# A change to a kernel

A Trainium2 kernel in raw Bass for eight cores. Each change is traced through the code before it is run; then its result is given, and at the end why.

## The inputs

From the reference program:

~~~python
kernel_name = 'mk_perceiver_d1_seqx_r4_b9b533'
~~~

The reference program's inputs, by name, type and shape, before any split over the cores:

~~~text
x: float32 [64, 32, 1024]
ctx_4096: float32 [64, 257, 1024]
L0_xattn_Wq_d: float32 [1024, 128]
L0_xattn_W_qk: float32 [128, 1024]
L0_xattn_Wkv_d: float32 [1024, 64]
L0_xattn_Wv_u: float32 [64, 1024]
L0_attn_w_down: float32 [128, 1024]
L0_attn_b_down: float32 [128]
L0_attn_w_up: float32 [1024, 128]
L0_attn_b_up: float32 [1024]
L0_attn_gate1: float32 []
L0_attn_hy_in_w: float32 [552, 128]
L0_attn_hy_conv_w: float32 [288, 1, 7]
L0_attn_hy_conv_b: float32 [288]
L0_attn_hy_dt_bias: float32 [4]
L0_attn_hy_A_log: float32 [4]
L0_attn_hy_D: float32 [4]
L0_attn_hy_fcD_w: float32 [4, 256]
L0_attn_hy_norm_w: float32 [256]
L0_attn_hy_out_w: float32 [128, 256]
L0_ffn_A: float32 [4, 16, 1024]
L0_ffn_B: float32 [4, 1024, 16]
L0_ffn_Wr: float32 [4, 1024]
~~~

## The kernel

This version passes the check below. Parts that the changes do not touch are left out, as marked.

~~~python
import numpy as np
import concourse.bass as bass
import concourse.mybir as mybir
from contextlib import ExitStack
F32 = mybir.dt.float32
ACT = mybir.ActivationFunctionType
ALU = mybir.AluOpType
AX = mybir.AxisListType
CORES = 8
P = 128
L, COLUMNS, E = 64, 32, 1024
NB = COLUMNS // CORES
TOK = L * NB
TILES = TOK // P
EC = E // P
# ... lines 16 to 20 left out
H, LQ, LKV, HD = 16, 128, 64, 64
PAIRS = L // 2
# ... lines 23 to 27 left out
SLOTS = 5
# ... lines 29 to 32 left out
DM, DIN, DST, NH, TAPS = 128, 256, 16, 4, 7
HP = DIN // NH
FT = DIN // P
GROUPS, GB = 2, 2
GT = GB * L
LAYERS = 2
# ... lines 39 to 43 left out
NMID = NE * R
# ... lines 45 to 50 left out
BUSY = {"experts": 7, "gates": 2}
QB_ZEROED, WVU_ZEROED, PADS_MADE = 2, 3, 4
WAYS = 2
CONST = {"ident": P, "segf": P, "segb": P, "reach": WAYS * L, "own": L, "tri": NE * NE}
SMALL = {"conv0": TAPS, "cbias": FT + 1, "drow": NH, "fcd": FT * NH, "normw": FT, "bdown": 1, "dtb": NH, "alog": NH, "gate": 1}
# ... lines 56 to 67 left out
def program(nc, d, out_d):
    with ExitStack() as scope:
# ... lines 70 to 81 left out
        REACH, TRI = const("reach").rearrange("p (w l) -> p w l", l=L), const("tri").rearrange("p (a b) -> p a b", b=NE)
        EPSC, MEANS, EMEANS = sb("EPSC", [P, 1]), sb("MEANS", [P, P]), sb("EMEANS", [P, P])
# ... lines 84 to 105 left out
        OWT = sb("OWT", [P, FT, DM])
        TURN = sb("TURN", [P, FT, P + NH])
        ANEG, GATE = sb("ANEG", [P, NH]), sb("GATE", [P, 4])
        HR = sb("HR", [P, TILES, NW])
        U = sb("U", [P, LAYERS + 1, NB, L])
        BM, CP = sb("BM", [DST, NB, L]), sb("CP", [DST, NB, L + 2])
        SP = sb("SP", [P, 10, GROUPS * WAYS * NH])
        DT, AD = sb("DT", [P, GROUPS, WAYS, NH]), sb("AD", [P, GROUPS, WAYS, NH])
        GD = sb("GD", [P, GROUPS, NH])
# ... lines 115 to 126 left out
        CONV, XS, SZ, DEC, GH, RS = carve((PAIRS - 4) % SLOTS, [(TOK,), (FT, TOK), (FT, TOK), (GROUPS, WAYS, NH, L), (GROUPS, WAYS, NH, L), (GROUPS, GT)])
        W, DG, GM, XT, YZ, SQ = carve((PAIRS - 3) % SLOTS, [
            (GROUPS, NH, L), (GROUPS, NH, L), (GROUPS, WAYS, L), (GROUPS, DIN), (GROUPS, FT, GT), (GROUPS, FT, GT)])
        FREE_SLOT = PAIRS % SLOTS
        WUP, WUPN, BUP = carve(FREE_SLOT, [(E,), (EC, DM), (E,)])
# ... lines 132 to 138 left out
        MID = sb("MID", [P, TILES, NOUT])
        LG = MID[:, :, NMID:NA]
        LMAX, GSUM = sb("LMAX", [P, TILES]), sb("GSUM", [P, 2, TILES])
        CMP, RANK = sb("CMP", [P, 2, TILES, NE, NE]), sb("RANK", [P, 6, TILES, NE])
        MG, MGT = sb("MG", [P, TILES, NMID]), sb("MGT", [P, P])
        def bank(name):
            return scope.enter_context(nc.psum_tensor(name, [P, 512], F32))
        CT_PS = [bank("CT_PS0"), bank("CT_PS1")]
        S_PS = [bank("S_PS0"), bank("S_PS1")]
        C_PS, PT_PS, CTX_PS, GEN_PS = bank("C_PS"), bank("PT_PS"), bank("CTX_PS"), bank("GEN_PS")
        H_PS = [CT_PS[0], S_PS[0]]
        WMEAN_PS = CT_PS[0]
        X0_PS, DT_PS, X1_PS, BC_PS, Z_PS, F_PS = C_PS, PT_PS, [S_PS[0], S_PS[1]], GEN_PS, CTX_PS, CT_PS[0]
        XT_PS = [CT_PS[1], F_PS]
        SEG_PS, Y_PS, O_PS = [DT_PS, BC_PS], [[X0_PS, X1_PS[0]], [X1_PS[1], XT_PS[0]]], [Z_PS, F_PS]
        LIN_PS = [DT_PS, BC_PS]
        LOW_PS = Z_PS
        X3_PS = [SEG_PS, Y_PS[0]]
        MID_PS, MGT_PS = Y_PS[1]
        const_loaded, small_loaded, wkv_loaded = sem("const_loaded"), sem("small_loaded"), sem("wkv_loaded")
        lasts_loaded, lasts_filled, lasts_copied, last_put = sem("lasts_loaded"), sem("lasts_filled"), sem("lasts_copied"), sem("last_put")
        x_loaded = [sem(f"x_loaded{t}") for t in range(TILES)]
        k_loaded = [[sem(f"k_loaded{s}_{n}") for n in range(PARTS)] for s in range(SLOTS)]
        piece_loaded = [sem(f"piece_loaded{n}") for n in range(PIECES)]
        query_w_loaded, value_w_loaded, down_w_loaded = sem("query_w_loaded"), sem("value_w_loaded"), sem("down_w_loaded")
        scan_w_loaded, mid_w_loaded, last_w_loaded = sem("scan_w_loaded"), sem("mid_w_loaded"), sem("last_w_loaded")
        stats_made, mv_made, var_made, rstd_made = sem("stats_made"), sem("mv_made"), sem("var_made"), sem("rstd_made")
        consts_made = sem("consts_made")
        pl_kept, plt_filled, pd_made, group_filled = sem("pl_kept"), sem("plt_filled"), sem("pd_made"), sem("group_filled")
        xn_made = sem("xn_made")
# ... lines 169 to 183 left out
        def sems(name):
            return [sem(f"{name}{g}") for g in range(GROUPS)]
        dt_filled, x0_filled, bc_filled, z_filled = sem("dt_filled"), sem("x0_filled"), sem("bc_filled"), sem("z_filled")
        sp_step, sp_exp, sp_ln, ad_made, dec_made = sem("sp_step"), sem("sp_exp"), sem("sp_ln"), sem("ad_made"), sems("dec_made")
        conv_step, bc_made, x1_made, xs_made, z_made = sem("conv_step"), sem("bc_made"), sem("x1_made"), sem("xs_made"), sem("z_made")
        gs_step, gh_made, x1_filled, xt_filled, seg_filled = sems("gs_step"), sems("gh_made"), sems("x1_filled"), sems("xt_filled"), sems("seg_filled")
        gm_filled, gm_made, gd_made, dg_made = sem("gm_filled"), sem("gm_made"), sems("gd_made"), sems("dg_made")
        xt_made, seg_exp, w_made = sems("xt_made"), sems("seg_exp"), sems("w_made")
        y_filled, yz_made, sq_made, o_filled, ms_filled = sems("y_filled"), sems("yz_made"), sems("sq_made"), sems("o_filled"), sems("ms_filled")
        ms_ln, rs_made, u_made = sems("ms_ln"), sems("rs_made"), sems("u_made")
# ... lines 194 to 199 left out
        def steps_of(version, t):
            return U[:, version, :, t * L // TILES:(t + 1) * L // TILES]
        def by_column(view):
            return view.rearrange("p (l b) -> p b l", b=NB)
        def by_step(view):
            return view.rearrange("p (b l) -> p b l", l=L)
        def decays_and_reach(g):
            return AD[:, g, :, :].unsqueeze(3).broadcast_to([P, WAYS, NH, L]), REACH.unsqueeze(2).broadcast_to([P, WAYS, NH, L])
        def sizes_and_products(g):
            return DT[:, g, :, :].unsqueeze(3).broadcast_to([P, WAYS, NH, L]), GM[:, g, :, :].unsqueeze(2).broadcast_to([P, WAYS, NH, L])
        def turned(g):
            return XT_PS[g][:, 0:FT * (P + NH)].rearrange("p (k f) -> p k f", f=P + NH)[:, :, 0:P]
        def of(g):
            return slice(GB * g, GB * (g + 1))
        def tokens(g):
            return slice(GT * g, GT * (g + 1))
        block = scope.enter_context(nc.Block())
        @block.sync
        def _(sp):
            sp.dma_start(IDENT, d["ident"]).then_inc(const_loaded, 16)
            for t in range(TILES):
                sp.dma_start(X[:, t, :], d["x"][t]).then_inc(x_loaded[t], 16)
            sp.dma_start(WQ[:, :, :], d["wq"]).then_inc(query_w_loaded, 16)
            sp.dma_start(WQK[:, :], d["wqk"]).then_inc(query_w_loaded, 16)
            sp.dma_start(WKV[:, :, :], d["wkv"]).then_inc(wkv_loaded, 16)
            def context_rows(i, first, n):
                row = 2 * KMAIN
                return d["ctx"][i][:, first * row:(first + n) * row].rearrange("p (e c n) -> p e c n", c=2, n=KMAIN)
            def load_pair(i):
                wait(sp, ct_filled, i - SLOTS + 1)
                pieces, loaded = (PARTS, k_loaded[i % SLOTS]) if i < PAIRS - 1 else (PIECES, piece_loaded)
                n = EC // pieces
                for piece in range(pieces):
                    sp.dma_start(K[:, i % SLOTS, piece * n:(piece + 1) * n, :, :], context_rows(i, piece * n, n)).then_inc(loaded[piece], 16)
            sp.dma_start(KL[:, :, :, :], d["ctxl"]).then_inc(lasts_loaded, 16)
            for i in range(PAIRS):
                load_pair(i)
                if i == SMALL_AFTER:
                    sp.dma_start(SMALLS[:, :], d["smalls"]).then_inc(small_loaded, 16)
                if i == VALUE_AFTER:
                    sp.wait_ge(consts_made, WVU_ZEROED)
                    for odd in range(2):
                        rows = slice(odd * LKV, (odd + 1) * LKV)
                        sp.dma_start(WVU[rows, odd, :], d["wvu"][rows]).then_inc(value_w_loaded, 16)
            sp.dma_start(WA[:, :, :], d["wa"]).then_inc(down_w_loaded, 16)
            sp.wait_ge(ct_filled, PAIRS - SLOTS + 1)
            sp.dma_start(WUPN[:, :, :], d["wupn"]).then_inc(mid_w_loaded, 16)
            sp.dma_start(BUPC[:, :], d["bupc"]).then_inc(mid_w_loaded, 16)
            sp.dma_start(CONSTS[:, P:], d["consts"]).then_inc(scan_w_loaded, 16)
# ... lines 249 to 255 stand in the diff
                for half, made in ((1, out_dve), (0, out_act)) if t else ((0, out_act), (1, out_dve)):
                    sp.wait_ge(made, t + 1)
                    sp.dma_start(out_d[t][:, half * HALF:(half + 1) * HALF], XN[:, t, half * HALF:(half + 1) * HALF]).then_inc(out_sent, 16)
            sp.wait_ge(out_sent, 16 * 2 * TILES)
        @block.gpsimd
        def _(pool):
            pool.memset(EPSC[:, :], EPS)
            pool.memset(PL[:, :], 0.0)
            pool.memset(MHALF[:, :], -0.5)
            pool.memset(MEANS[:, :], 1.0 / DIN)
            pool.memset(EMEANS[:, :], 1.0 / E)
            pool.memset(WN[:, :, NW:], 1.0 / E).then_inc(consts_made, 1)
# ... lines 268 to 272 left out
            def rstd(block, t):
                pool.wait_ge(mv_made, block * TILES + t + 1)
                pool.tensor_tensor(VE[:, t:t + 1], MV[:, t, 1:2], EPSC[:, :], ALU.add).then_inc(var_made, 1)
# ... lines 276 to 280 left out
            pool.memset(CP[:, :, L + 1:L + 2], 0.0).then_inc(consts_made, 1)
            def base(t):
                pool.wait_ge(xn2_made, 2 * t + 2)
                pool.tensor_tensor(X[:, t, :], X[:, t, :], XN[:, t, :], ALU.add).then_inc(base_step, 1)
            def shifts(t):
                pool.wait_ge(rstd_made, TILES + t + 1)
                pool.tensor_scalar(SHIFT[:, 0:1], RSTD[:, 1, t:t + 1], 1.0, None, ALU.add)
                pool.tensor_scalar(SHIFT[:, 1:2], MV[:, t, 0:1], RSTD[:, 1, t:t + 1], -1.0, ALU.mult, ALU.mult).then_inc(shift_made, 1)
            def weight_sums():
                n = EC // 2
                pool.wait_ge(down_w_loaded, 16)
                pool.tensor_tensor(WSUM[:, :, :], WA[:, 0:n, :], WA[:, n:, :], ALU.add).then_inc(wsum_step, 1)
                for step in range(1, WSUM_STEPS):
                    n //= 2
                    pool.wait_ge(wsum_step, step)
                    pool.tensor_tensor(WSUM[:, 0:n, :], WSUM[:, 0:n, :], WSUM[:, n:2 * n, :], ALU.add).then_inc(wsum_step, 1)
# ... lines 297 to 319 left out
            for t in range(TILES):
                pool.wait_ge(sqx_made, 2 * t + 1)
                pool.tensor_scalar(VAR[:, t, 2:3], VAR[:, t, t:t + 1], 1.0 / E, EPS, ALU.mult, ALU.add).then_inc(sum_made, 1)
                pool.wait_ge(sqx_made, 2 * t + 2)
                pool.wait_ge(sum_made, t + 1)
                pool.tensor_scalar(VE[:, t:t + 1], VAR[:, t, 1 - t:2 - t], 1.0 / E, VAR[:, t, 2:3], ALU.mult, ALU.add).then_inc(var_made, 1)
                power(2, t)
        @block.vector
        def _(dve):
# ... lines 329 to 391 left out
            def add_up(t, half, src):
                lo, hi = half * HALF, (half + 1) * HALF
                dve.wait_ge(up_filled, 2 * t + half + 1)
                V.tensor_tensor(X[:, t, lo:hi], X[:, t, lo:hi], src[:, :], ALU.add).then_inc(x_added, 1)
            def centred(half):
                part = slice(half * EC // 2, (half + 1) * EC // 2)
                dve.wait_ge(wmean_filled, 1)
                V.tensor_tensor(WN[:, part, 0:NW], WA[:, part, :], WMEAN_PS[:, 0:NW].unsqueeze(1).broadcast_to([P, EC // 2, NW]),
                                ALU.subtract).then_inc(wn_made, 1)
            def turning():
                dve.wait_ge(small_loaded, 16)
                for k in range(FT):
                    V.tensor_copy(TURN[:, k, k * NH:k * NH + P], IDENT)
                    last = V.tensor_copy(TURN[:, k, P * (1 - k):P * (1 - k) + NH], small("fcd").rearrange("p (k h) -> p k h", h=NH)[:, k, :])
# ... lines 406 to 412 stand in the diff
                dve.wait_ge(early_exp, 2)
                V.tensor_scalar(ANEG[:, :], ANEG[:, :], -1.0, None, ALU.mult)
                V.tensor_scalar(GATE[:, 2:3], GATE[:, 1:2], 1.0, None, ALU.add).then_inc(gate_step, 1)
                dve.wait_ge(gate_step, 1)
                V.reciprocal(GATE[:, 0:1], GATE[:, 2:3]).then_inc(gate_step, 1)
                dve.wait_ge(gate_step, 2)
                V.tensor_scalar(GATE[:, 2:3], GATE[:, 0:1], 1.0, None, ALU.add)
                V.tensor_scalar(GATE[:, 3:4], GATE[:, 0:1], -1.0, 1.0, ALU.mult, ALU.add).then_inc(gate_step, 1)
            for i in range(PAIRS + 2):
                if i > GROUP and (i - 1) % GROUP == 0:
                    spread_lasts((i - 2) // GROUP)
                begin, keep, end = (softmax_begin, i - 1), (keep_ctx, i - 2), (softmax_end, i - 1)
# ... lines 425 to 429 left out
                if i == 11:
                    turning()
                if i in (TILE_AT, TILE_AT + 1):
                    add_up(0, i - TILE_AT, GEN_PS)
                if i == TILE_AT + 3:
                    stats(1, 0)
                if i == TILE_AT + 4:
                    dve.wait_ge(rstd_made, TILES + 1)
                    for half in range(2):
                        normalise(1, 0, half, xn2_made)
            for half in range(2):
# ... lines 441 to 446 stand in the diff
                    dve.wait_ge(dt_filled, y + 1)
                    done = V.tensor_tensor(v.rearrange("p (b h) -> p b h", h=NH), DT_PS[:, 0:GROUPS * WAYS * NH].rearrange("p (b h) -> p b h", h=NH),
                                           small("dtb").unsqueeze(1).broadcast_to([P, GROUPS * WAYS, NH]), ALU.add)
                elif step == 3:
                    dve.wait_ge(sp_exp, y + 1)
                    done = V.tensor_scalar(diff, e, 1.0, 1.0, ALU.add, ALU.subtract)
                else:
                    dve.wait_ge(sp_step, SP_STEPS * y + step - 1)
                    if step == 2:
                        V.tensor_scalar(m, v, 0.0, None, ALU.max)
                        done = V.scalar_tensor_tensor(na, v, -1.0, v, ALU.mult, ALU.min)
                    elif step == 4:
                        V.scalar_tensor_tensor(kept, diff, 0.0, e, ALU.is_equal, ALU.mult)
                        done = V.scalar_tensor_tensor(den, diff, 0.0, diff, ALU.is_equal, ALU.add)
                    elif step == 5:
                        done = V.reciprocal(r, den)
                    elif step == 6:
                        V.tensor_tensor(kept, kept, m, ALU.add)
# ... lines 465 to 468 left out
                    else:
                        done = V.tensor_tensor(DT[:, :, :, :].rearrange("p g w h -> p (g w h)"), f, kept, ALU.add)
                done.then_inc(sp_step, 1)
            def log_decays(y):
                dve.wait_ge(sp_step, SP_STEPS * (y + 1))
                V.tensor_tensor(AD[:, :, :, :].rearrange("p g w h -> p (g w) h"), DT[:, :, :, :].rearrange("p g w h -> p (g w) h"),
                                ANEG[:, :].unsqueeze(1).broadcast_to([P, GROUPS * WAYS, NH]), ALU.mult).then_inc(ad_made, 1)
# ... lines 476 to 478 left out
            def tap(y, k):
                out = by_step(CONV[:, :])
                src = by_step(X0_PS[:, 0:TOK])
                w = small("conv0", TAPS - 1 - k)
                if k == 0:
                    dve.wait_ge(x0_filled, y + 1)
                    done = V.tensor_scalar(out, src, w, small("cbias", 0), ALU.mult, ALU.add)
                else:
                    dve.wait_ge(conv_step, TAPS * y + k)
                    done = V.scalar_tensor_tensor(out[:, :, k:], src[:, :, 0:L - k], w, out[:, :, k:], ALU.mult, ALU.add)
                done.then_inc(conv_step, 1)
            def reaching_products(y):
                dve.wait_ge(gm_filled, y + 1)
                V.tensor_tensor(GM[:, :, :, :], F_PS[:, 0:GROUPS * WAYS * L].rearrange("p (g w l) -> p g w l", w=WAYS, l=L),
                                REACH.unsqueeze(1).broadcast_to([P, GROUPS, WAYS, L]), ALU.mult).then_inc(gm_made, 1)
            def skip_factors(y, g):
                dve.wait_ge(xt_filled[g], y + 1)
                V.tensor_tensor(GD[:, g, :], XT_PS[g][:, P:P + NH], small("drow"), ALU.add).then_inc(gd_made[g], 1)
            def skip_diagonals(y, g):
                dve.wait_ge(gd_made[g], y + 1)
                V.tensor_tensor(DG[:, g, :, :], GD[:, g, :].unsqueeze(2).broadcast_to([P, NH, L]),
                                OWN.unsqueeze(1).broadcast_to([P, NH, L]), ALU.mult).then_inc(dg_made[g], 1)
            def scaled_products(y, g):
                dve.wait_ge(gm_made, y + 1)
                V.tensor_tensor(GH[:, g, :, :, :], *sizes_and_products(g), ALU.mult).then_inc(gh_made[g], 1)
# ... lines 504 to 515 stand in the diff
                dve.wait_ge(y_filled[g], y + 1)
                dve.wait_ge(z_made, y + 1)
                for b in range(GB):
                    at = slice((GB * g + b) * L, (GB * g + b + 1) * L)
                    last = V.tensor_tensor(YZ[:, g, :, b * L:(b + 1) * L], Y_PS[g][b][:, 0:FT * L].rearrange("p (k l) -> p k l", l=L), SZ[:, :, at], ALU.mult)
                last.then_inc(yz_made[g], 1)
            def output(y, g):
                dve.wait_ge(o_filled[g], y + 1)
                dve.wait_ge(rs_made[g], y + 1)
                V.tensor_tensor(U[:, y + 1, of(g), :].rearrange("p b l -> p (b l)"), O_PS[g][:, 0:GT], RS[:, g, :],
                                ALU.mult).then_inc(u_made[g], 1)
            def linear_part():
                dve.wait_ge(lin_copied, 2)
                dve.wait_ge(low_made, 1)
                V.tensor_scalar(SDEV[:, :], MV[:, :, 1], EPS, None, ALU.add).then_inc(sdev_made, 1)
                dve.wait_ge(sdev_made, 1)
                V.tensor_tensor(SDEV[:, :], SDEV[:, :], RSTD[:, 1, :], ALU.mult).then_inc(sdev_made, 1)
                dve.wait_ge(sdev_made, 2)
                V.tensor_scalar(SDEV[:, :], SDEV[:, :], 1.0, None, ALU.add).then_inc(sdev_made, 1)
                dve.wait_ge(sdev_made, 3)
                for t in range(TILES):
                    V.scalar_tensor_tensor(RA[:, t, 0:NA], HR[:, t, DM:], SDEV[:, t:t + 1], LIN[:, LIN_BIAS, 0:NA], ALU.mult, ALU.add)
                V.tensor_scalar(RA[:, :, NA], MV[:, :, 0], LIN[:, LIN_BIAS, NA:], None, ALU.add)
            for y in range(LAYERS):
                for step in range(1, SP_STEPS + 1):
                    softplus(y, step)
                    if 1 < step < SP_STEPS:
                        tap(y, step - 2)
                log_decays(y)
# ... lines 545 to 561 stand in the diff
                    linear_part()
                for g in range(GROUPS):
                    output(y, g)
                if y == 0:
                    with_bias(1)
            def mix(t):
                if t == 0:
                    dve.wait_ge(xm_made, 1)
                    for g in range(GROUPS):
                        dve.wait_ge(u_made[g], LAYERS)
                V.scalar_tensor_tensor(by_column(HF[:, t, :]), steps_of(LAYERS, t), GATE[:, 3:4], steps_of(0, t), ALU.mult, ALU.add).then_inc(hf_made, 1)
            for t in range(TILES):
                mix(t)
            dve.wait_ge(mid_filled, 1)
            V.tensor_tensor(MID[:, :, :], RA[:, :, :], MID_PS[:, 0:TILES * NOUT].rearrange("p (t n) -> p t n", t=TILES), ALU.add).then_inc(mid_made, 1)
# ... lines 577 to 582 left out
            def top_two(n):
# ... lines 584 to 591 left out
                if n == 3:
                    return V.tensor_tensor(gt, gt, eq, ALU.add)
# ... lines 594 to 596 left out
            def gates(t, n):
                if n == 1:
                    dve.wait_ge(top_step, TOP_STEPS)
                    dve.wait_ge(top_exp, t + 1)
                    return V.tensor_tensor(em[:, t, :], ex[:, t, :], keep[:, t, :], ALU.mult)
                dve.wait_ge(gates_step, (GATE_STEPS - 1) * t + n - 1)
                if n == 2:
                    return V.reduce_sum(GSUM[:, 0, t:t + 1], em[:, t, :], AX.X)
                if n == 3:
                    return V.reciprocal(GSUM[:, 1, t:t + 1], GSUM[:, 0, t:t + 1])
                if n == 4:
                    return V.tensor_scalar(gate[:, t, :], em[:, t, :], GSUM[:, 1, t:t + 1], RSTD[:, 2, t:t + 1], ALU.mult, ALU.mult)
                return V.scalar_tensor_tensor(MG[:, t, :].rearrange("p (e r) -> p e r", r=R), MID[:, t, 0:NMID].rearrange("p (e r) -> p e r", r=R), DELTA_SCALE,
                                              gate[:, t, :].unsqueeze(2).broadcast_to([P, NE, R]), ALU.mult, ALU.mult)
# ... lines 611 to 613 left out
            V.tensor_tensor(XN[:, 1, HALF:], X3_PS[1][1][:, :], X[:, 1, HALF:], ALU.add).then_inc(sum_kept, 1)
            for t in range(TILES):
                for n in range(1, GATE_STEPS + 1):
                    gates(t, n).then_inc(mg_made if n == GATE_STEPS else gates_step, 1)
            for t in range(TILES):
                dve.wait_ge(delta_filled, TILES + t)
                if t:
                    last = V.tensor_tensor(XN[:, t, HALF:], X3_PS[t][1][:, :], X[:, t, HALF:], ALU.add)
# ... lines 622 to 625 left out
        def _(act):
            A = nc.scalar
            LN_EXP = "natural_log_exp_and_others"
            A.preload_act_table_set(LN_EXP)
            act.wait_ge(consts_made, 1)
            for half in range(2):
                act.wait_ge(xnt_filled, half + 1)
                A.copy(XNT[:, 4 * half:4 * half + 4, 0, :], S_PS[half][:, :].rearrange("p (a b) -> p a b", a=4)).then_inc(xnt_copied, 1)
            def copy_ct(i):
                act.wait_ge(ct_filled, i + 1)
                wait(act, c_filled, i - 1)
                A.copy(CT[:, i % 2, 0:KMAIN], CT_PS[i % 2][:, 0:KMAIN]).then_inc(ct_copied, 1)
            def numerators(i):
# ... lines 639 to 642 left out
                A.activation(PR[:, i % 2, :], S_PS[i % 2][:, 0:NKV], ACT.Exp, bias=NEGMAX[:, one], scale=1.0,
                             accum_out=SUMS[:, one]).then_inc(exp_made, 1)
            def copy_pt(i):
                act.wait_ge(pt_filled, i + 1)
                wait(act, ctx_filled, i - 1)
                A.copy(PT[:, i % 2, :, :].rearrange("p a b -> p (a b)"), PT_PS[:, 0:KMAIN]).then_inc(pt_copied, 1)
            def copy_xt2(t, half, src):
                act.wait_ge(xt2_filled, 2 * t + half + 1)
                A.copy(XNT[:, 4 * half:4 * half + 4, t, :], src[:, :].rearrange("p (a b) -> p a b", a=4)).then_inc(xt2_copied, 1)
            def copy_linear(part):
                act.wait_ge(lin_filled, part + 1)
                A.copy(LIN[:, part, :], LIN_PS[part][:, 0:NOUT]).then_inc(lin_copied, 1)
            def copy_down(t, src, n):
# ... lines 656 to 658 left out
                A.activation(HR[:, t, 0:n], src[:, 0:n], ACT.Copy, scale=RSTD[:, 1, t:t + 1] if t else 1.0).then_inc(hr_made, 1)
            act.wait_ge(cq_filled, 1)
            A.copy(CQT[:, :, :, :].rearrange("p i a b -> p (i a b)"), CT_PS[1][:, 0:TOK]).then_inc(cq_copied, 1)
            act.wait_ge(consts_made, QB_ZEROED)
            for n in range(2):
                act.wait_ge(q_filled, n + 1)
                for a in range(2):
                    part = slice(a * LKV, (a + 1) * LKV)
                    A.activation(QB[part, :, a, :].rearrange("p i (h b) -> p h i b", b=NB)[:, 4 * n:4 * (n + 1)],
                                 S_PS[n][part, :].rearrange("p (h i b) -> p h i b", h=4, b=NB), ACT.Copy, scale=SCALE).then_inc(q_act, 1)
            act.wait_ge(lasts_filled, 1)
            A.copy(CTL[:, :], CT_PS[1][:, 0:PAIRS]).then_inc(lasts_copied, 1)
            copy_ct(0)
            act.wait_ge(lasts_filled, 2)
            A.copy(CLT[:, :], C_PS[0:PAIRS, 0:P]).then_inc(lasts_copied, 1)
            for i in range(1, PAIRS + 1):
# ... lines 675 to 677 left out
                if i == 9:
                    act.wait_ge(small_loaded, 16)
                    A.activation(GATE[:, 1:2], small("gate"), ACT.Exp, scale=-1.0).then_inc(early_exp, 1)
                    A.activation(ANEG[:, :], small("alog"), ACT.Exp).then_inc(early_exp, 1)
# ... lines 682 to 686 left out
            A.preload_act_table_set("gelu_and_others")
            copy_down(1, CT_PS[1], DM)
            for t in range(TILES):
                act.wait_ge(ht_filled, t + 1)
                last = A.activation(steps_of(0, t), by_column(H_PS[t][:, 0:P]), ACT.Gelu, bias=small("bdown"))
            last.then_inc(u0_made, 1)
            A.preload_act_table_set(LN_EXP)
            for y in range(LAYERS):
                act.wait_ge(sp_step, SP_STEPS * y + 2)
                A.activation(SP[:, 8, :], SP[:, 2, :], ACT.Exp).then_inc(sp_exp, 1)
                act.wait_ge(sp_exp, y + 1)
                A.activation(SP[:, 7, :], SP[:, 8, :], ACT.Ln, bias=1.0).then_inc(sp_ln, 1)
# ... lines 699 to 704 stand in the diff
                for g in range(GROUPS):
# ... lines 706 to 724 stand in the diff
                        last = A.activation(OWT[:, k, :], OWT[:, k, :], ACT.Copy, scale=small("normw", k))
                    last.then_inc(owt_made, 1)
                    act.wait_ge(shift_made, 1)
                    A.activation(X[:, 1, :], X[:, 1, :], ACT.Identity, bias=SHIFT[:, 1:2], scale=SHIFT[:, 0:1]).then_inc(base_step, 1)
                    act.wait_ge(gate_step, 3)
                    A.activation(U[:, 0, :, :], U[:, 0, :, :], ACT.Copy, scale=GATE[:, 2:3]).then_inc(xm_made, 1)
                for g in range(GROUPS):
                    act.wait_ge(yz_made[g], y + 1)
                    A.activation(SQ[:, g, :, :], YZ[:, g, :, :], ACT.Square).then_inc(sq_made[g], 1)
                if y == 0:
                    copy_linear(LIN_UP)
# ... lines 736 to 741 stand in the diff
                    copy_linear(LIN_BIAS)
            def copy_gated(t):
                rows = slice(t * NMID, (t + 1) * NMID)
                act.wait_ge(mg_filled, t + 1)
                A.copy(MGT[rows, :], MGT_PS[rows, 0:P]).then_inc(mgt_made, 1)
            def squares(t, half):
                place = XN[:, t, half * HALF:(half + 1) * HALF]
                src = X3_PS[t][half][:, :]
                if t == half == 1:
                    act.wait_ge(sum_kept, 1)
                    src = place
                else:
                    act.wait_ge(x3_filled, 2 * TILES if t else half + 1)
                A.activation(place, src, ACT.Square, bias=NEGMEAN[:, t:t + 1], accum_out=VAR[:, t, half:half + 1]).then_inc(sqx_made, 1)
            def numerators_of_gates(t):
                act.wait_ge(rstd_made, 2 * TILES + t + 1)
                A.activation(RANK[:, 4, t, :], RANK[:, 5, t, :], ACT.Exp, scale=RSTD[:, 2, t:t + 1]).then_inc(top_exp, 1)
# ... lines 759 to 768 left out
            for t in range(TILES):
                act.wait_ge(delta_filled, 2 * TILES if t else 1)
                A.copy(XN[:, t, 0:HALF], X3_PS[t][0][:, :]).then_inc(out_act, 1)
        @block.tensor
        def _(pe):
            mm, tr = nc.tensor.matmul, nc.tensor.transpose
            pe.wait_ge(const_loaded, 16)
            def keep_busy(out, n):
                for _ in range(n):
                    mm(out[:, 0:P], IDENT, IDENT, start=True, stop=True)
            def transposes(out, rows, t, half):
                for m in range(4):
                    e = 4 * half + m
                    last = tr(out[:, m * P:(m + 1) * P], rows[:, t, e * P:(e + 1) * P], IDENT)
                return last
            def keys_chunks(i, first, end):
                for e in range(first, end):
                    for c in range(2):
                        last = mm(CT_PS[i % 2][c * LKV:(c + 1) * LKV, 0:KMAIN], WKV[:, e, :], K[:, i % SLOTS, e, c, :], start=e == 0, stop=e == EC - 1)
# ... lines 788 to 799 left out
            def scores(i):
# ... lines 801 to 803 left out
                mm(S_PS[i % 2][:, 0:NKV], QB[:, i, :, :].rearrange("p a n -> p (a n)"), CT[:, i % 2, :], start=True, stop=True).then_inc(s_filled, 1)
# ... lines 805 to 820 left out
            def weighted(i):
# ... lines 822 to 826 left out
                for c in range(KC):
                    for a in range(2):
                        part = slice(a * LKV, (a + 1) * LKV)
                        last = mm(CTX_PS[part, n * QW:(n + 1) * QW], C[:, i % 3, c, part], PT[:, i % 2, c, part], start=n == c == 0, stop=False, skip_group_check=True)
                last.then_inc(ctx_filled, 1)
            def weighted_lasts(g):
                pe.wait_ge(pd_made, g + 1)
                for a in range(2):
                    part = slice(a * LKV, (a + 1) * LKV)
                    last = mm(CTX_PS[part, 0:GROUP * QW], CLT[:, part], PD[:, a, :, :].rearrange("p j q -> p (j q)"), start=False, stop=True, skip_group_check=True)
                last.then_inc(group_filled, 1)
            def values_up(t, half, out):
                for n in range(H // 4):
                    h = half * H // 4 + n
                    last = mm(out[:, n * 2 * HD:(n + 1) * 2 * HD], CTXH[:, t, h, :], WVU[:, :, h * HD:(h + 1) * HD], start=True, stop=True)
                last.then_inc(up_filled, 1)
            def down(t, out, first, end, lo, hi, done):
                weights = WN if t else WA
                for e in range(first, end):
                    last = mm(out[:, 0:hi - lo], XNT[:, e, t, :], weights[:, e, lo:hi], start=e == 0, stop=e == EC - 1)
                if end == EC:
                    last.then_inc(done, 1)
            def linear_up():
                for e in range(EC):
                    last = mm(LIN_PS[LIN_UP][:, 0:NOUT], WUPN[:, e, :], WN[:, e, DM:], start=e == 0, stop=e == EC - 1)
                last.then_inc(lin_filled, 1)
            def linear_bias():
                for e in range(EC):
                    last = mm(LIN_PS[LIN_BIAS][:, 0:NOUT], BUPC[:, e:e + 1].broadcast_to([P, P]), WN[:, e, DM:], start=e == 0, stop=e == EC - 1)
# ... lines 856 to 865 left out
            for e in range(EC):
                last = mm(CT_PS[1][:, 0:TOK], WQ[:, e, :], XNT[:, e, :, :].rearrange("p t n -> p (t n)"), start=e == 0, stop=e == EC - 1)
            last.then_inc(cq_filled, 1)
            pe.wait_ge(cq_copied, 1)
            for n, out in enumerate((*S_PS, CTX_PS, GEN_PS)):
                for m in range(4):
                    h = 4 * n + m
                    for a in range(2):
                        last = mm(out[a * LKV:(a + 1) * LKV, m * P:(m + 1) * P], WQK[:, h * LKV:(h + 1) * LKV], CQT[:, :, a, :], start=True, stop=True)
# ... lines 875 to 877 left out
            for e in range(EC):
                for a in range(2):
                    last = mm(CT_PS[1][a * LKV:(a + 1) * LKV, 0:PAIRS], WKV[:, e, :], KL[:, e, a, :], start=e == 0, stop=e == EC - 1)
# ... lines 881 to 934 left out
            mm(WMEAN_PS[:, 0:NW], EMEANS[:, :], WSUM[:, 0, :], start=True, stop=True).then_inc(wmean_filled, 1)
# ... lines 936 to 952 left out
            def filtered(outs, first, rows, y, groups, lo=0, hi=TAPS):
                for k in range(lo, hi):
                    for out, g in zip(outs, groups):
                        last = mm(by_step(out)[:, :, k:], TAPW[:, TAPS - 1 - k, first:first + rows], U[:, y, of(g), 0:L - k], start=k == 0, stop=k == TAPS - 1,
                                  skip_group_check=True)
                return last
            def products(y):
                pe.wait_ge(bc_made, GROUPS * (y + 1))
                for b in range(NB):
                    g, rows = b // GB, slice(b % GB * L, (b % GB + 1) * L)
                    for way in range(WAYS):
                        at = (g * WAYS + way) * L
                        last = mm(F_PS[rows, at:at + L], BM[:, b, :], CP[:, b, 2 * way:2 * way + L], start=True, stop=True)
                last.then_inc(gm_filled, 1)
            def project(y):
                wait(pe, lin_copied, y)
                for g in range(GROUPS):
                    if g == 1 and EARLY_TAPS[y]:
                        filtered([X1_PS[0][:, 0:GT]], 0, P, y, [0], 0, EARLY_TAPS[y])
                    wait(pe, *((u0_made, 1) if y == 0 else (u_made[g], y)))
                    mine = U[:, y, of(g), :].rearrange("p b l -> p (b l)")
                    last_dt = mm(DT_PS[:, g * WAYS * NH:(g + 1) * WAYS * NH], mine, INW[:, 2 * DIN + NBC:], start=True, stop=True)
                    last_x0 = mm(X0_PS[:, tokens(g)], INW[:, DIN:DIN + P], mine, start=True, stop=True)
                last_dt.then_inc(dt_filled, 1)
# ... lines 977 to 983 stand in the diff
                if y == 0:
                    pe.wait_ge(low_made, 1)
                for k in range(FT):
                    last = mm(Z_PS[:, k * TOK:(k + 1) * TOK], INW[:, k * P:(k + 1) * P], flat, start=True, stop=True)
                last.then_inc(z_filled, 1)
            def by_time(y):
                pe.wait_ge(turn_made, 1)
                pe.wait_ge(xs_made, y + 1)
                pe.wait_ge(x1_made, GROUPS * (y + 1))
                for g in range(GROUPS):
                    if g == 1:
                        pe.wait_ge(gm_made, y + 1)
                    for k in range(FT):
                        last = mm(XT_PS[g][:, k * P:(k + 1) * P + NH], XS[:, k, tokens(g)], TURN[:, k, :], start=k == 0, stop=k == FT - 1, skip_group_check=True)
                    last.then_inc(xt_filled[g], 1)
            def segments(y, g):
                pe.wait_ge(dec_made[g], y + 1)
                if g == 1:
                    pe.wait_ge(bc_made, GROUPS * (y + 1))
# ... lines 1003 to 1021 stand in the diff
                pe.wait_ge(yz_made[g], y + 1)
# ... lines 1023 to 1028 stand in the diff
                last.then_inc(ms_filled[g], 1)
            def rows_before(t, half):
# ... lines 1031 to 1038 stand in the diff
                if y == LAYERS - 1:
                    pe.wait_ge(x_added, 3 * TILES)
# ... lines 1041 to 1058 stand in the diff
            last.then_inc(mid_filled, 1)
            for t in range(TILES):
                for half in (1, 0) if t else (0, 1):
                    mm(X3_PS[t][half][:, :], HF[:, t, :], WUP[:, half * HALF:(half + 1) * HALF], start=t == half == 1, stop=True,
                       skip_group_check=True).then_inc(x3_filled, 1)
            pe.wait_ge(mid_made, 1)
            keep_busy(MID_PS, BUSY["experts"])
            def gated_across(t):
                rows = slice(t * NMID, (t + 1) * NMID)
                pe.wait_ge(mg_made, t + 1)
                mm(MGT_PS[rows, 0:P], MG[:, t, :], IDENT, start=True, stop=True).then_inc(mg_filled, 1)
            gated_across(0)
            keep_busy(MID_PS, BUSY["gates"])
            for t in range(TILES):
                rows = slice(t * NMID, (t + 1) * NMID)
                for half in (1, 0) if t else (0, 1):
                    pe.wait_ge(mgt_made, t + 1)
                    mm(X3_PS[t][half][:, :], MGT[rows, :], BT[rows, half * HALF:(half + 1) * HALF], start=False, stop=True,
                       skip_group_check=True).then_inc(delta_filled, 1)
# ... lines 1078 to 1083 left out
def core_output(tiles):
    return tiles.reshape(L, NB, E)
def constants():
    column, step = np.divmod(np.arange(P), L)
    s, j, same = step[:, None], step[None, :], column[:, None] == column[None, :]
    t = np.arange(L)[None, :]
# ... lines 1090 to 1092 left out
def kernel(x, ctx_4096, L0_xattn_Wq_d, L0_xattn_W_qk, L0_xattn_Wkv_d, L0_xattn_Wv_u, L0_attn_w_down, L0_attn_b_down, L0_attn_w_up, L0_attn_b_up,
# ... lines 1094 to 1104 left out
    def rows(v):
        return np.broadcast_to(np.asarray(v).reshape(1, -1), (P, np.asarray(v).size))
    bx, bbc = conv_b[:DIN].reshape(FT, P), bc_rows(conv_b[DIN:])
    smalls = {
        "conv0": conv_w[:P], "cbias": np.concatenate([bx.T, column(np.concatenate([np.pad(bbc, (0, L - NBC)), bbc]))], axis=1),
        "drow": rows(L0_attn_hy_D), "fcd": chunked(np.asarray(L0_attn_hy_fcD_w).T).reshape(P, FT * NH), "normw": np.asarray(L0_attn_hy_norm_w).reshape(FT, P).T,
        "bdown": np.asarray(L0_attn_b_down)[:, None], "dtb": rows(L0_attn_hy_dt_bias), "alog": rows(L0_attn_hy_A_log), "gate": rows(L0_attn_gate1),
    }
    keys = ctx.reshape(PAIRS, 2, NKV, EC, P)
    shared = {
# ... lines 1115 to 1126 left out
        "b_up": np.ascontiguousarray(L0_attn_b_up),
# ... lines 1128 to 1138 left out
    return np.ascontiguousarray(np.concatenate([core_output(result.results[c]["out"]) for c in range(CORES)], axis=1))
~~~

## The check

Each version is built for the chip and then run in the instruction-level simulator with its race detector on. The run must end, and the outputs must be finite and agree with the reference within bounds. A version can fail by a data race, a semaphore race, a deadlock, NaN or inf, wrong values, a read of memory that it has not written, or a refusal by the build. The simulator fills memory that was never written with NaN and refuses most reads of bytes that still belong to an earlier tile.

## Change 1, to the kernel above

~~~diff
--- before.py
+++ after.py
@@ -249,7 +249,7 @@
             sp.dma_start(INW[:, :], d["inw"]).then_inc(scan_w_loaded, 16)
             sp.dma_start(TAPB[:, :, :].rearrange("p k c -> p (k c)"), d["taps"].partition_broadcast(P)).then_inc(scan_w_loaded, 16)
             sp.dma_start(OWT[:, :, :], d["owt"]).then_inc(scan_w_loaded, 16)
-            sp.dma_start(BUP[:, :], d["b_up"].partition_broadcast(P)).then_inc(last_w_loaded, 16)
+            sp.dma_start(BUP[:, :], d["b_up"].partition_broadcast(P)).then_inc(mid_w_loaded, 16)
             sp.dma_start(WUP[:, :], d["wup"]).then_inc(last_w_loaded, 16)
             sp.dma_start(BT[:, :], d["bt"]).then_inc(last_w_loaded, 16)
             for t in range(TILES):
@@ -406,7 +406,7 @@
                 last.then_inc(turn_made, 1)
             def with_bias(t):
                 if t == 0:
-                    dve.wait_ge(last_w_loaded, 16 * 3)
+                    dve.wait_ge(mid_w_loaded, 48)
                 dve.wait_ge(base_step, t + 1)
                 V.tensor_tensor(X[:, t, :], X[:, t, :], BUP[:, :], ALU.add).then_inc(x_added, 1)
             def weights():
@@ -441,6 +441,7 @@
                 centred(half)
                 add_up(1, half, S_PS[half])
             stats(1, 1)
+            with_bias(0)
             def softplus(y, step):
                 v, m, na, diff, den, r, kept, ln, e, f = (SP[:, n, :] for n in range(10))
                 if step == 1:
@@ -504,12 +505,8 @@
             def both_ways(y, g):
                 dve.wait_ge(gh_made[g], y + 1)
                 V.tensor_tensor(GH[:, g, 0, :, :], GH[:, g, 0, :, :], GH[:, g, 1, :, :], ALU.add).then_inc(gs_step[g], 1)
-            def with_skip(y, g):
-                dve.wait_ge(dg_made[g], y + 1)
-                dve.wait_ge(gs_step[g], 2 * y + 1)
-                V.tensor_tensor(GH[:, g, 0, :, :], GH[:, g, 0, :, :], DG[:, g, :, :], ALU.add).then_inc(gs_step[g], 1)
             def kernel_of_steps(y, g):
-                dve.wait_ge(gs_step[g], 2 * y + 2)
+                dve.wait_ge(gs_step[g], y + 1)
                 dve.wait_ge(seg_exp[g], y + 1)
                 V.tensor_tensor(W[:, g, :, :], W[:, g, :, :], GH[:, g, 0, :, :], ALU.mult).then_inc(w_made[g], 1)
             def gated(y, g):
@@ -545,17 +542,17 @@
                 tap(y, TAPS - 1)
                 for g in range(GROUPS):
                     decays(y, g)
-                if y == 0:
-                    with_bias(0)
                 reaching_products(y)
-                for g in range(GROUPS):
-                    scaled_products(y, g)
-                    both_ways(y, g)
-                    skip_factors(y, g)
-                    skip_diagonals(y, g)
-                    with_skip(y, g)
-                for g in range(GROUPS):
-                    kernel_of_steps(y, g)
+                scaled_products(y, 0)
+                both_ways(y, 0)
+                skip_factors(y, 0)
+                skip_diagonals(y, 0)
+                scaled_products(y, 1)
+                both_ways(y, 1)
+                skip_factors(y, 1)
+                kernel_of_steps(y, 0)
+                skip_diagonals(y, 1)
+                kernel_of_steps(y, 1)
                 for g in range(GROUPS):
                     gated(y, g)
                 if y == LAYERS - 1:
@@ -699,6 +696,7 @@
                 if y == 0:
                     act.wait_ge(low_filled, 1)
                     A.activation(HR[:, 1, DM:], LOW_PS[:, 0:NA], ACT.Copy, scale=RSTD[:, 1, 1:2]).then_inc(low_made, 1)
+                A.preload_act_table_set("silu_and_others")
                 if y == 0:
                     act.wait_ge(consts_made, PADS_MADE)
                 act.wait_ge(bc_filled, y + 1)
@@ -706,19 +704,21 @@
                     b, c = (slice(g * L + at, g * L + at + DST) for at in (0, CROW))
                     A.activation(BM[:, of(g), :].rearrange("p b l -> p (b l)"), BC_PS[b, 0:GT], ACT.Silu, bias=small("cbias", FT)[b, :])
                     A.activation(CP[:, of(g), 1:L + 1], by_step(BC_PS[c, 0:GT]), ACT.Silu, bias=small("cbias", FT)[c, :]).then_inc(bc_made, 1)
-                for g in range(GROUPS):
+                act.wait_ge(z_filled, y + 1)
+                A.activation(SZ[:, :, :].rearrange("p k n -> p (k n)"), Z_PS[:, :], ACT.Silu).then_inc(z_made, 1)
+                def second_part(g):
                     act.wait_ge(x1_filled[g], y + 1)
                     A.activation(XS[:, 1, tokens(g)], X1_PS[g][:, 0:GT], ACT.Silu, bias=small("cbias", 1)).then_inc(x1_made, 1)
+                second_part(0)
                 act.wait_ge(conv_step, TAPS * (y + 1))
                 A.activation(XS[:, 0, :], CONV[:, :], ACT.Silu).then_inc(xs_made, 1)
-                act.wait_ge(z_filled, y + 1)
-                A.activation(SZ[:, :, :].rearrange("p k n -> p (k n)"), Z_PS[:, :], ACT.Silu).then_inc(z_made, 1)
+                second_part(1)
                 A.preload_act_table_set(LN_EXP)
                 for g in range(GROUPS):
+                    act.wait_ge(xt_filled[g], y + 1)
+                    A.copy(XT[:, g, :].rearrange("p (k f) -> p k f", f=P), turned(g)).then_inc(xt_made[g], 1)
                     act.wait_ge(seg_filled[g], y + 1)
                     A.activation(W[:, g, :, :].rearrange("p h l -> p (h l)"), SEG_PS[g][:, 0:NH * L], ACT.Exp).then_inc(seg_exp[g], 1)
-                    act.wait_ge(gd_made[g], y + 1)
-                    A.copy(XT[:, g, :].rearrange("p (k f) -> p k f", f=P), turned(g)).then_inc(xt_made[g], 1)
                 if y == 0:
                     act.wait_ge(scan_w_loaded, 64)
                     for k in range(FT):
@@ -736,6 +736,7 @@
                 for g in range(GROUPS):
                     act.wait_ge(ms_filled[g], y + 1)
                     A.activation(RS[:, g, :], O_PS[g][:, GT:2 * GT], ACT.Ln, bias=EPSC[:, :]).then_inc(ms_ln[g], 1)
+                for g in range(GROUPS):
                     act.wait_ge(ms_ln[g], y + 1)
                     A.activation(RS[:, g, :], RS[:, g, :], ACT.Exp, scale=-0.5).then_inc(rs_made[g], 1)
                 if y == 0:
@@ -977,7 +978,10 @@
                 last_x0.then_inc(x0_filled, 1)
                 wait(pe, lin_copied, 2 * y)
                 filtered([BC_PS[g * L:g * L + NBC, 0:GT] for g in range(GROUPS)], P, NBC, y, range(GROUPS)).then_inc(bc_filled, 1)
+                gates(y)
                 for g in range(GROUPS):
+                    if g == 1:
+                        products(y)
                     filtered([X1_PS[g][:, 0:GT]], 0, P, y, [g], 0 if g else EARLY_TAPS[y]).then_inc(x1_filled[g], 1)
             def gates(y):
                 flat = U[:, y, :, :].rearrange("p b l -> p (b l)")
@@ -1003,19 +1007,24 @@
                 for way in range(WAYS):
                     last = mm(SEG_PS[g][:, 0:NH * L], SEGM[way], DEC[:, g, way, :, :].rearrange("p h l -> p (h l)"), start=way == 0, stop=way == WAYS - 1)
                 last.then_inc(seg_filled[g], 1)
-            def results(y, g):
-                pe.wait_ge(w_made[g], y + 1)
-                pe.wait_ge(xt_made[g], y + 1)
-                if g == 1:
-                    pe.wait_ge(xt_made[0], y + 1)
+            def by_head(y, g, kernel, first, last_one):
                 for k in range(FT):
                     for b in range(GB):
                         rows = slice(b * L, (b + 1) * L)
                         for half in range(2):
                             h = 2 * k + half
-                            last = mm(Y_PS[g][b][half * HP:(half + 1) * HP, k * L:(k + 1) * L], XT[rows, g, h * HP:(h + 1) * HP], W[rows, g, h, :],
-                                      start=True, stop=True)
-                last.then_inc(y_filled[g], 1)
+                            last = mm(Y_PS[g][b][half * HP:(half + 1) * HP, k * L:(k + 1) * L], XT[rows, g, h * HP:(h + 1) * HP], kernel[rows, g, h, :],
+                                      start=first and k == 0, stop=last_one, skip_group_check=True)
+                return last
+            def skips(y, g):
+                pe.wait_ge(dg_made[g], y + 1)
+                pe.wait_ge(xt_made[g], y + 1)
+                if g == 1:
+                    pe.wait_ge(xt_made[0], y + 1)
+                by_head(y, g, DG, True, False)
+            def results(y, g):
+                pe.wait_ge(w_made[g], y + 1)
+                by_head(y, g, W, False, True).then_inc(y_filled[g], 1)
             def out_project(y, g):
                 pe.wait_ge(z_made, y + 1)
                 pe.wait_ge(owt_made, 1)
@@ -1023,6 +1032,7 @@
                 for k in range(FT):
                     last = mm(O_PS[g][:, 0:GT], OWT[:, k, :], YZ[:, g, k, :], start=k == 0, stop=k == FT - 1)
                 last.then_inc(o_filled[g], 1)
+            def mean_squares(y, g):
                 pe.wait_ge(sq_made[g], y + 1)
                 for k in range(FT):
                     last = mm(O_PS[g][:, GT:2 * GT], MEANS[:, :], SQ[:, g, k, :], start=k == 0, stop=k == FT - 1)
@@ -1031,8 +1041,6 @@
                 mm(X3_PS[t][half][:, :], IDENT, X[:, t, half * HALF:(half + 1) * HALF], start=True, stop=False, skip_group_check=True)
             for y in range(LAYERS):
                 project(y)
-                gates(y)
-                products(y)
                 by_time(y)
                 for g in range(GROUPS):
                     segments(y, g)
@@ -1041,18 +1049,22 @@
                     pe.wait_ge(seg_exp[0], LAYERS)
                     rows_before(0, 0)
                 if y == 0:
-                    pe.wait_ge(mid_w_loaded, 32)
+                    pe.wait_ge(mid_w_loaded, 48)
                     pe.wait_ge(seg_exp[0], 1)
                     linear_up()
-                for g in range(GROUPS):
-                    results(y, g)
-                for g in range(GROUPS):
-                    out_project(y, g)
+                skips(y, 0)
+                results(y, 0)
+                skips(y, 1)
+                results(y, 1)
+                out_project(y, 0)
+                mean_squares(y, 0)
+                mean_squares(y, 1)
+                out_project(y, 1)
                 if y == 0:
                     linear_bias()
             rows_before(0, 1)
             rows_before(1, 0)
-            pe.wait_ge(last_w_loaded, 48)
+            pe.wait_ge(last_w_loaded, 32)
             for t in range(TILES):
                 pe.wait_ge(hf_made, t + 1)
                 last = mm(MID_PS[:, t * NOUT:(t + 1) * NOUT], HF[:, t, :], LIN[:, LIN_UP, :], start=True, stop=True)
~~~

### Trace

1. Hunks in order.
- SP: the BUP DMA increments `mid_w_loaded` instead of `last_w_loaded`.
- DVE `with_bias(0)`: waits `mid_w_loaded` 48 and moves to just after `stats(1, 1)`.
- DVE: `with_skip` is gone, and `kernel_of_steps` waits `gs_step[g]` at y + 1.
- DVE loop: the two groups' steps are interleaved by hand.
- ACT: adds a `silu_and_others` preload. SZ moves ahead of the X1 part, which is split around XS[:, 0].
- ACT: the XT copy moves before the segment Exp and waits `xt_filled[g]` instead of `gd_made[g]`.
- ACT: the RS Ln and Exp run in two loops.
- PE `project`: calls `gates`, and calls `products` before the second X1 filter.
- PE: `skips` adds XT·DG into Y_PS before `results`. `mean_squares` is split from `out_project`, with order out 0, ms 0, ms 1, out 1.
- PE waits: `mid_w_loaded` 48, `last_w_loaded` 32.

2. DMA counts. `mid_w_loaded` receives WUPN, BUPC and BUP, which is 3 × 16 = 48. Both printed waits ask for the full 48, so no partial sum of engine completions can meet them. `last_w_loaded` keeps WUP and BT, which is 32, and PE waits 32. These agree.

3. Can `with_bias(0)` at its earlier place block, or be released by the wrong increment? It needs `base_step` ≥ 1. The printed increments are Pool `base(t)` and the ACT scaling of X[:, 1, :]. The ACT one follows a Silu of CONV that waits `conv_step`, a DVE count made after `with_bias(0)`, so it cannot come first. Pool's `base(0)` waits `xn2_made` 2, made in the pair loop at `TILE_AT + 4`. Pool's call order is left out. `x_added` still totals 4 + 2 = 6, matching `3 * TILES`. No fault shows in the printed lines.

4. `gs_step` counts. `both_ways` increments once per y and g. For y = 0 the value is 1 and the wait is 1; for y = 1 both are 2. The count closes.

5. Is the moved skip the same number? Before, W = exp(seg) · (GH + DG); now Y = XTᵀ·DG + XTᵀ·(exp(seg)·GH). These agree if exp(seg) is 1 on the diagonal, where OWN appears to be nonzero. The constants are left out, but an unscaled skip term is what `drow` plus the fcd product describe. No wrong value is shown.

6. Written bits in Y_PS. In `skips`, k = 0 has `start=True` for each b and half. With HP = 64, half 0 covers partitions 0–63 and half 1 covers 64–127, so each start clears its own two quadrants of bank Y_PS[g][b]. At k = 1, `start=False` meets clear bits in columns 64–127 and overwrites. `results` with `first=False` then finds set bits and adds. The Trainium skill's page on PSUM states exactly this rule: clear over bank × quadrants, add where set. No other matmul comes between the pair. The accumulation is sound.

7. Who last read the banks that `skips` overwrites? Y_PS[0] is C_PS and S_PS[0]. C_PS was read by the taps, done before `xs_made`, which `by_time` waited for. S_PS[0] and S_PS[1] were read for `x1_made`, also awaited there. Y_PS[1][1] is CT_PS[1] = XT_PS[0], read by ACT (`xt_made[0]`, awaited) and by DVE `skip_factors(y, 0)`, which precedes `dg_made[1]` through `gd_made[0]`. DG is rewritten at y = 1 only after `y_filled` of y = 0, which follows the PE reads. These overwrites are ordered.

8. Project order. PE issues bc, Z, X1 group 0, products, X1 group 1. ACT issues BC, Z, X1 group 0, XS[:, 0], X1 group 1. Products waits `bc_made` 2, which ACT makes with no need of X1. Gates waits `low_made`, made before BC on ACT. `gates` is defined later in the text than `project` but before the call. No cycle appears. On DVE, `kernel_of_steps(0)` waits `seg_exp[0]`, and ACT reaches it after `xt_filled[0]` and `seg_filled[0]`; PE issues both without needing DG. That does not lock either.

9. The removed `gd_made` wait on ACT. What did it order? DVE `skip_factors` runs
`dve.wait_ge(xt_filled[g], y + 1)` and reads `XT_PS[g][:, P:P + NH]`. ACT now runs
`act.wait_ge(xt_filled[g], y + 1)` and reads `turned(g)`, the first P columns of each k of the same XT_PS[g]. Each XT_PS is one 2 KiB bank (CT_PS[1], CT_PS[0]), and both reads span all 128 partitions. For y = 0, g = 0, `xt_filled[0]` becoming 1 releases both engines. ACT needs no DVE count after it; DVE needs no ACT count before `skip_factors(0, 0)` that falls after the XT copy. Nothing orders the two. The Trainium skill's PSUM page says two engines on the same bank × quadrant collide, ScalarE read with VectorE read included and disjoint columns included. This is an unordered pair of accesses to one bank.

10. The new order ms 1, out 1. `mean_squares(y, 1)` writes `O_PS[1][:, GT:2 * GT]` and increments `ms_filled[1]`. PE then issues `out_project(y, 1)`, whose waits `z_made`, `owt_made` and `yz_made[1]` are already met (`sq_made[1]` implies the last). It writes `O_PS[1][:, 0:GT]`. ACT, on `ms_filled[1]`, reads `O_PS[1][:, GT:2 * GT]` with Ln. No semaphore sits between that read and the two matmuls. O_PS[1] is F_PS, a single bank, and all quadrants are touched, so a TensorE write and a ScalarE read of one bank are unordered. Before, `ms_filled` came after the output projection in the same function, which kept them apart. The bytes differ (columns 0–127 against 128–255), so this is a bank conflict and not a value overlap. Clearing bits with `start` does not alter the mean data.

11. Group 0 of the same pair: `out_project(y, 0)` finishes before `mean_squares(y, 0)` completes, because matmuls complete in program order. DVE's `output` waits `rs_made`, after ACT's reads. That bank is safe.

12. Weighing. Counts, accumulation bits and operands hold, and no deadlock is visible. Two places lose their bank ordering: the ACT/DVE reads of XT_PS[g], met first at y = 0, and the PE write against the ACT Ln on O_PS[1]. The first follows from a wait that was removed, the second from the new order of `mean_squares(y, 1)` before `out_project(y, 1)`, and both are unordered on any schedule. The forecast is a PSUM bank conflict at XT_PS first. The remaining doubt is whether the detector judges by bank or only by overlapping bytes.

Verdict before the run: it fails with a data race (chance of passing: 23 in 100).

### Result

The version failed with a data race.

~~~text
PsumBankConflict: PSUM bank conflict (core 0): Activation READ(CT_PS1) and the earlier DVE READ(CT_PS1) both use PSUM bank 1, partitions 0-31, and nothing orders them: the earlier instruction is DVE instruction #233 and engine Activation is only synchronized with DVE instructions through #227.
Prior Instruction I-826 : DVE TensorTensor wait:S[xt_filled0]>=1 out=[dt.float32@GD_set:[[8, 128], [1, 4]]] in=[dt.float32@CT_PS1_set+128:[[512, 128], [1, 4]], dt.float32@SMALLS_set+10:[[34, 128], [1, 4]]] op=AluOpType.add  update:S[gd_made0]++1
Current Instruction I-1375 : ACT TensorCopy wait:S[xt_filled0]>=1 out=[dt.float32@K_set+17664:[[20480, 128], [1, 256]]] in=[dt.float32@CT_PS1_set:[[512, 128], [132, 2], [1, 128]]]  update:S[xt_made0]++1
~~~

## Trying a fix

Step 9 found this fault: DVE I-826, `skip_factors(0, 0)`, and ACT I-1375, the XT copy, both wait only `xt_filled0` and read CT_PS1. A repair needs ACT ordered after the DVE read; `gd_made[g]` supplies that for both groups. Step 10's unordered pair on `O_PS[1]` is mended too.

~~~diff
--- before.py
+++ after.py
@@ -716,5 +716,5 @@
                 A.preload_act_table_set(LN_EXP)
                 for g in range(GROUPS):
-                    act.wait_ge(xt_filled[g], y + 1)
+                    act.wait_ge(gd_made[g], y + 1)
                     A.copy(XT[:, g, :].rearrange("p (k f) -> p k f", f=P), turned(g)).then_inc(xt_made[g], 1)
                     act.wait_ge(seg_filled[g], y + 1)
@@ -1059,6 +1059,6 @@
                 out_project(y, 0)
                 mean_squares(y, 0)
+                out_project(y, 1)
                 mean_squares(y, 1)
-                out_project(y, 1)
                 if y == 0:
                     linear_bias()
~~~

`gd_made[g]` follows the DVE read, which itself waits `xt_filled[g]`, so the copy has both orders. Both `skip_factors` calls precede the first `kernel_of_steps`, so ACT's new wait closes no cycle. With `out_project(y, 1)` first, `ms_filled[1]` follows every write to `O_PS[1]` that precedes the Ln. The counts do not change. The remaining risk lies in left-out lines, such as where Pool calls `base(0)` and who else waits on the moved counts. Chance of passing: 84 in 100.

The patched version passed the check.

The pass confirms that the patched version orders the two reads of each `XT_PS[g]`. It does not show that the `O_PS[1]` hunk was needed, since no run tested it alone, and the patched version was not run on a chip. The try says that a repair needs ACT ordered after the DVE read. That is one of two orders: the rule would equally be kept if the DVE read were ordered after ACT's copy. The patch cures the fault. It gives up the overlap of ACT's copy with DVE's `skip_factors` and the change's order of `mean_squares(y, 1)` before `out_project(y, 1)`. The printed lines show no further place to mend.

## Why change 1 failed

The deciding rule is on the Trainium skill's PSUM page: two engines may not use one bank and quadrant at once, reads against reads included, whichever columns they touch. Before the change, ACT waited for `gd_made[g]`, which DVE increments on its own read. The page measured PSUM_COLLISION with mostly wrong data for colliding readers, so a chip would be harmed whenever the two reads overlap in time (not run).

The trace in hindsight. The forecast was right, and step 9 decided it. Step 12's doubt whether the detector judges "by bank or only by overlapping bytes" is settled: by bank, as the columns are disjoint.

Step 10's second fault, PE writing `O_PS[1]` beside ACT's Ln, was not reported by any run, but the printed lines bear it out. The patched version lacks it: both matmuls of `out_project(y, 1)` are issued before those of `mean_squares(y, 1)`, and matmuls complete in program order, so `ms_filled[1]` releases the Ln only after both sets.

Step 3 rested on Pool's left-out call order, and step 5 on left-out constants. The pass shows no fault in either.

To carry over. When a wait on one reader's count is replaced by a wait on the writer's count, check whether the old wait also kept two engines' reads of one PSUM bank and quadrant apart, even where their columns are disjoint.
